# A change to a kernel

A Trainium2 kernel in raw Bass for eight cores. Each change is traced through the code before it is run; then its result is given, and at the end why.

## The inputs

From the reference program:

~~~python
kernel_name = 'mk_recurrent_d1_jaxref_1024_9f5075'
def setup_inputs(seed: int = 0):
    np.random.seed(seed)
    _w = jnp.asarray
    def _L0_attn_setup():
        import jax, jax.numpy as jnp
        import numpy as np
        DECAY_MIN = 0.9
        DECAY_MAX = 0.999
        def _reference_tuple_inner(x, Wq, Wk, Wv, Wo, bo, Wg, bg, decay_param):
            B, L, D = x.shape
            M = Wq.shape[1]
            decay = DECAY_MIN + jax.nn.sigmoid(decay_param) * (DECAY_MAX - DECAY_MIN)
            q = x @ Wq
            k = x @ Wk
            v = x @ Wv
            gates = jax.nn.sigmoid(x @ Wg + bg)[..., 0]
            S0 = jnp.zeros((B, M, M), x.dtype)
            def scan_fn(S, inp):
                q_t, k_t, v_t, g_t = inp
                gk = k_t * g_t[:, None]
                gv = v_t * g_t[:, None]
                S = decay * S + gk[:, :, None] * gv[:, None, :]
                out_t = jnp.einsum('bd,bde->be', q_t, S)
                return (S, out_t)
            S_final, outs = jax.lax.scan(scan_fn, S0, (q.transpose(1, 0, 2), k.transpose(1, 0, 2), v.transpose(1, 0, 2), gates.T))
            outs = outs.transpose(1, 0, 2)
            y = outs @ Wo + bo
            return (y, S_final)
        key = jax.random.key(seed)
        ks = jax.random.split(key, 6)
        B, L, D, M = (8, 4096, 1024, 64)
        s = 0.02
        return {'x': jax.random.normal(ks[0], (B, L, D), jnp.float32), 'Wq': jax.random.normal(ks[1], (D, M), jnp.float32) * s, 'Wk': jax.random.normal(ks[2], (D, M), jnp.float32) * s, 'Wv': jax.random.normal(ks[3], (D, M), jnp.float32) * s, 'Wo': jax.random.normal(ks[4], (M, D), jnp.float32) * s, 'bo': jnp.zeros((D,), jnp.float32), 'Wg': jax.random.normal(ks[5], (D, 1), jnp.float32) * s, 'bg': jnp.zeros((1,), jnp.float32), 'decay_param': jnp.full((1,), 0.5, jnp.float32)}
    _L0_attn_in = _L0_attn_setup()
    def _L0_ffn_setup():
        import jax, jax.numpy as jnp
        import numpy as np
        DIM = 1024
        HIDDEN = 3072
        SCALE = 1.0 / 127.0
        def _dequant(w_int, dtype):
            return w_int.astype(dtype) * jnp.asarray(SCALE, dtype)
        key = jax.random.key(seed)
        k_x, k_g, k_u, k_d = jax.random.split(key, 4)
        x = jax.random.normal(k_x, (4, 2048, DIM), dtype=jnp.float32)
        w_gate = jax.random.randint(k_g, (HIDDEN, DIM), -127, 128, dtype=jnp.int32)
        w_up = jax.random.randint(k_u, (HIDDEN, DIM), -127, 128, dtype=jnp.int32)
        w_down = jax.random.randint(k_d, (DIM, HIDDEN), -127, 128, dtype=jnp.int32)
        return {'x': x, 'w_gate': w_gate, 'w_up': w_up, 'w_down': w_down}
    _L0_ffn_in = _L0_ffn_setup()
    _d = {
        "L0_attn_x": _L0_attn_in["x"],
        "L0_attn_Wq": _L0_attn_in["Wq"],
        "L0_attn_Wk": _L0_attn_in["Wk"],
        "L0_attn_Wv": _L0_attn_in["Wv"],
        "L0_attn_Wo": _L0_attn_in["Wo"],
        "L0_attn_bo": _L0_attn_in["bo"],
        "L0_attn_Wg": _L0_attn_in["Wg"],
        "L0_attn_bg": _L0_attn_in["bg"],
        "L0_attn_decay_param": _L0_attn_in["decay_param"],
        "L0_ffn_w_gate": _L0_ffn_in["w_gate"],
        "L0_ffn_w_up": _L0_ffn_in["w_up"],
        "L0_ffn_w_down": _L0_ffn_in["w_down"],
    }
    _x0 = _d["L0_attn_x"]
    _d["L0_attn_x"] = jax.random.normal(jax.random.fold_in(jax.random.key(seed), 1), (4, 4096, 1024), dtype=_x0.dtype)
    del _x0
    return _d
~~~

## The kernel

This version passes the check below. Parts that the changes do not touch are left out, as marked.

~~~python
import numpy as np
import ml_dtypes
from contextlib import ExitStack
import concourse.bass as bass
import concourse.mybir as mybir
from concourse.bass_utils import run_bass_kernel_spmd
F32 = mybir.dt.float32
F16 = mybir.dt.float16
BF16 = mybir.dt.bfloat16
I32 = mybir.dt.int32
AF = mybir.ActivationFunctionType
OP = mybir.AluOpType
D = 1024
M = 64
H = 3072
N = 2048
NH = N // 2
NCH = N // 128
HCH = NCH // 2
NDC = D // 128
NHC = H // 128
WC = 194
NXS = 4
NGU = 5
NPAIR = NHC // 2
NCST = 64 + 192 + 4 + NCH + 2
QS = float(np.float32(1.0 / 127.0))
HS = 2.0 ** -7
EPS = 1e-5
DECAY_MIN, DECAY_MAX = 0.9, 0.999
SIDE = ("tr", "cw", "kvg", "qkT", "px", "S0", "score", "recur")
PLAIN = [(0, 0), (1, 0), (0, 1), (1, 1)]
DSEQ = [(0, 1), (0, 5), (0, 2), (0, 6), (1, 1), (0, 7), (0, 3), (0, 4), (1, 5), (1, 6), (1, 2), (1, 7), (1, 3), (1, 4)]
DSEQ += [(P, m) for P in range(2, 8) for m in (1, 5, 6, 2, 7, 3, 4)]
def down_stage(half, hooks, norms):
    out = []
    for k, (P, m) in enumerate(DSEQ[28 * half:28 * half + 28]):
        p = P % 4
        sums = lambda *which: [("SD", (P + 1, i)) for i in which] if p < 3 else []
        tail = lambda n: [("dres", (P, n)), ("dst", (P, n))]
        out.append(("dp", (P, m)))
        out += norms.get(k, [])
        behind = []
        if m == 1:
            out.append(("dB", P))
        elif m == 5:
            out.append(("dm5", P))
        elif m == 6:
            out.append(("addD", P))
            if p == 0:
                out += [("SD", (P, 4))] + [("TD", (half, 4, n)) for n in range(3)]
            else:
                out += sums(1, 2)
        elif m == 2:
            out += [("wo", (P, 0)), ("dsilu", (P, 0)), ("dfin", (P, 0))]
            if P != 4:
                behind = tail(0)
        elif m == 7:
            out += [("wo", (P, 1)), ("addM", P)]
            if p == 0:
                out += sums(1, 2)
            out += [("dsilu", (P, 1)), ("dfin", (P, 1))]
            behind = (tail(0) if P == 4 else []) + tail(1)
        elif m == 3:
            out += [("wo", (P, 2)), ("dsilu", (P, 2)), ("dfin", (P, 2))] + sums(3) + tail(2)
        else:
            out += [("tcopy_act", 0)] if P == 0 else []
            out += [("tcopy", 2)] if P == 2 else []
            out += [("dsilu", (P, 3)), ("dfin", (P, 3))] + sums(4) + tail(3)
            if P < 7:
                behind += [("res_load", 2 * P + 2), ("res_load", 2 * P + 3)]
            if P == 1:
                behind += [("tcopy", 1)]
        out += hooks.get(k, []) + behind
    return out
def stage_order():
    order = [("x_load", i) for i in range(8)]
    order += [("decay_0", 0), ("warm", 13), ("gate_load", 0), ("stats", 0), ("norm", 0), ("up_load", 0), ("tr", 0),
              ("warm", 6), ("stats", 1), ("norm", 1), ("tr", 1), ("warm", 3),
              ("stats", 2), ("norm", 2), ("wa_load", 0), ("ev", 0), ("tr", 2), ("warm", 8), ("ev", 1),
              ("stats", 3), ("norm", 3), ("gate_load", 1), ("tr", 3), ("warm", 4),
              ("ev", 2), ("stats", 4), ("norm", 4), ("up_load", 1), ("ev", 3), ("decay_1", 0), ("gate_load", 2)]
    order += [("gate", 0), ("plain", 0), ("up", 0), ("stats", 5), ("norm", 5), ("up_load", 2), ("tr", 4),
              ("stats", 6), ("norm", 6), ("gate_load", 3), ("tr", 5), ("kvg", 0), ("h", 0), ("ev", 4), ("kvg_ev", 0),
              ("kvg", 1), ("kvg", 2), ("tr", 6), ("stats", 7), ("norm", 7), ("up_load", 3), ("ev", 5),
              ("kvg_ev", 1), ("gate", 1), ("plain", 1), ("ev", 6), ("kvg_ev", 2), ("kvg", 3), ("tr", 7),
              ("ev", 7), ("kvg_ev", 3), ("up", 1), ("gate_load", 4), ("up_load", 4), ("px_load", 0)]
    order += [("gate", 2), ("plain", 2), ("up", 2), ("h", 1), ("TS_0", 1), ("h", 2), ("kvg", 4), ("kvg_ev", 4),
              ("px_load", 1)]
    order += [("gate", 3), ("plain", 3), ("up", 3), ("h", 3), ("TS_1", 1), ("kvg", 5), ("kvg_ev", 5),
              ("wd_load", 0), ("wd_load", 1), ("decay_2", 0)]
    slots = [[] for _ in range(4 * NPAIR)]
    slots[4] = [("kvg", 6), ("kvg_ev", 6), ("cw", 0)]
    slots[5] = [("kvg", 7), ("kvg_ev", 7)]
    slots[8] = [("gates_0", 0)]
    slots[10] = [("gates_1", 0)]
    slots[12] = [("kvs_v", 0)]
    slots[16] = [("kvs_k", 0)]
    slots[18] = [("zeros", 0)]
    for i in range(16):
        slots[max(4, 3 + 2 * i)].append(("px_sq", i))
        slots[5 + 2 * i].append(("px", i))
        if i % 2 == 1 and i // 2 + 2 < 8:
            slots[5 + 2 * i].append(("px_load", i // 2 + 2))
    for c in range(HCH):
        slots[10 + 2 * c].append(("qkT", c))
    slots[36] += [("px_gates_0", 0)]
    slots[37] += [("px_gates_1", 0)]
    slots[40] += [("px_gates_2", 0)]
    slots[41] += [("px_scale", 0)]
    slots[42] += [("px_scale", 1)]
    slots[43] += [("S0", 0)]
    slots[44] += [("res_load", 0), ("res_load", 1)]
    for n, pos in enumerate((34, 34, 35, 37, 39, 44)):
        slots[pos].append(("TD", (0, 1, n)))
    slots[45].append(("SD_early", (0, 1)))
    slots[46].append(("SD_early", (0, 2)))
    for k in range(5):
        slots[43 + k] += [("score", k), ("mask", k)]
        if k > 0:
            slots[43 + k].append(("recur", k - 1))
    for pos in range(4, 4 * NPAIR):
        order.append(("win", pos))
        order += slots[pos]
        order += [("wd_load", n) for n in range(2, 12) if 8 + (n - 2) * 7 // 3 == pos]
        order += [("wd_load", n) for n in range(12, NHC) if 30 + (n - 12) * 5 // 4 == pos]
    order += [("x_load", 8 + i) for i in range(NXS)]
    order += [("SD_late", (0, 1)), ("SD_late", (0, 2))] + [("TD", (0, 2, n)) for n in range(3)]
    order += [("SD", (0, 3))] + [("TD", (0, 3, n)) for n in range(3)]
    hooks = {0: [("recur", 4)], 1: [("score", 5), ("mask", 5)], 3: [("recur", 5)], 4: [("score", 6), ("mask", 6)],
             6: [("recur", 6), ("score", 7), ("mask", 7)], 8: [("recur", 7)]}
    hook = lambda k: hooks.setdefault(k, [])
    at = (7, 8, 9, 11, 12, 13, 15, 16)
    norms = {at[j] + 2: [("norm", 8 + j)] for j in range(1, 8)}
    for j in range(8):
        hook(at[j]).append(("stats", 8 + j))
    hook(8).append(("norm", 8))
    for j in range(8):
        if j < 4:
            hook(at[j] + 2).append(("x_load", 12 + j))
        hook(at[j] + 3).extend([("tr", 8 + j), ("ev", 8 + j)])
        hook(18 + j).extend([("kvg", 8 + j), ("kvg_ev", 8 + j)])
    hook(22).extend([("gu_pre", 24), ("gu_pre", 25)])
    hook(24).extend([("gu_pre", 26), ("gu_pre", 27), ("gu_pre", 28)])
    for i in range(4):
        hook(21 + i).append(("T_half", i))
    hook(26).extend([("S_half", 0), ("qkT", 8)])
    hook(27).extend([("S_half", 1), ("qkT", 9)])
    order += down_stage(0, hooks, norms)
    slots = [[] for _ in range(4 * NPAIR)]
    for c in range(2, HCH):
        slots[c].append(("qkT", 8 + c))
    slots[2].append(("gates_0", 1))
    slots[4].append(("gates_1", 1))
    slots[6].append(("kvs_v", 1))
    slots[7].append(("kvs_k", 1))
    for k in range(HCH):
        slots[12 + 3 * k] += [("score", 8 + k), ("mask", 8 + k)]
        slots[14 + 3 * k] += [("recur", 8 + k)]
    slots[40].append(("SD_early", (4, 1)))
    slots[44] += [("SD_early", (4, 2)), ("TD", (1, 2, 0))]
    slots[45].append(("TD", (1, 2, 1)))
    slots[46].append(("TD", (1, 2, 2)))
    for pos in range(4 * NPAIR):
        order += [("win", 4 * NPAIR + pos)] + slots[pos]
    order += [("SD_late", (4, 1)), ("SD_late", (4, 2))] + [("TD", (1, 2, n)) for n in range(3, 6)]
    order += [("SD", (4, 3))] + [("TD", (1, 3, n)) for n in range(3)]
    order += down_stage(1, {}, {})
    return order
def build_nc():
    nc = bass.Bass("TRN2", target_bir_lowering=False)
    xpfm = nc.dram_tensor("xpfm", [8, 128, NDC * 256], F32, kind="ExternalInput").ap()
    xtm = nc.dram_tensor("xtm", [N, D], F32, kind="ExternalInput").ap()
    wall = nc.dram_tensor("wall", [128, NDC * WC], F32, kind="ExternalInput").ap()
    wob = nc.dram_tensor("wob", [M + 1, D], F32, kind="ExternalInput").ap()
    wgu = nc.dram_tensor("wgu", [NHC, 128, 2048], I32, kind="ExternalInput").ap()
    wdt = nc.dram_tensor("wdt", [NHC, 128, 1024], I32, kind="ExternalInput").ap()
    cst = nc.dram_tensor("cst", [128, NCST], F32, kind="ExternalInput").ap()
    out = nc.dram_tensor("out", [N, D], F32, kind="ExternalOutput").ap()
    order = stage_order()
    with ExitStack() as stack:
        E_ = stack.enter_context
        sb = lambda name, shape, dt: E_(nc.sbuf_tensor(name, shape, dt))
# ... lines 184 to 192 left out
        wa = sb("wa", [128, NDC * WC], BF16)
        wo = sb("wo", [M + 1, D], BF16)
        qkv = sb("qkv", [128, HCH * 192], BF16)
        kvs = sb("kvs", [128, HCH * 128 + 64], BF16)
        kvp = sb("kvp", [128, NCH * 128], BF16)
        qkT = sb("qkT", [128, HCH * 256], BF16)
        outsa = sb("outsa", [M + 1, NH], BF16)
        pt = [sb(f"pt{i}", [128, 128], BF16) for i in range(2)]
        S_bf = [sb(f"S_bf{i}", [128, 128], BF16) for i in range(2)]
# ... lines 202 to 235 left out
        bank = [E_(nc.psum_tensor(f"bank{i}", [128, 512], F32)) for i in range(8)]
        W_A, W_B, W_D = bank[4:6], bank[0:2], bank[2:4]
        sem = lambda name: E_(nc.semaphore(name))
# ... lines 239 to 254 left out
        pe_S0 = sem("pe_S0")
        pe_score = sem("pe_score")
        pe_recur = sem("pe_recur")
        pe_gate = sem("pe_gate")
        pe_up = sem("pe_up")
        pe_m1 = sem("pe_m1")
        pe_m2 = sem("pe_m2")
        pe_m3 = sem("pe_m3")
        pe_m4 = sem("pe_m4")
        pe_m5 = sem("pe_m5")
        pe_m6 = sem("pe_m6")
        pe_m7 = sem("pe_m7")
        pe_wo = sem("pe_wo")
        pe_dprod = sem("pe_dprod")
        act_norm = sem("act_norm")
        act_xnT = sem("act_xnT")
        act_qkT = sem("act_qkT")
        act_pxsq = sem("act_pxsq")
        act_silu = sem("act_silu")
        act_seed = sem("act_seed")
        act_final = sem("act_final")
        act_dseed = sem("act_dseed")
        dve_const = sem("dve_const")
        dve_dcy = sem("dve_dcy")
        dve_cw = sem("dve_cw")
        dve_bst = sem("dve_bst")
        dve_mv = sem("dve_mv")
        dve_ve = sem("dve_ve")
        dve_xnT = sem("dve_xnT")
        dve_kvg = sem("dve_kvg")
        dve_zn = sem("dve_zn")
# ... lines 286 to 294 left out
        dve_mask = sem("dve_mask")
        dve_state = sem("dve_state")
        dve_T = sem("dve_T")
        dve_S = sem("dve_S")
# ... lines 299 to 306 left out
        pool_pw = sem("pool_pw")
        pool_rs = sem("pool_rs")
        pool_nb = sem("pool_nb")
        pool_e = sem("pool_e")
        pool_prs = sem("pool_prs")
        pool_pe = sem("pool_pe")
        pool_res = sem("pool_res")
        pool_zero = sem("pool_zero")
        def x_tile(i):
            if 4 <= i < 8:
                return wd[:, (i + 4) * 2048:(i + 5) * 2048].bitcast(F32)
            return xs[i % NXS][:]
        def x_landed(i):
            return (ld_x[i], 16) if i < 8 else (ld_x[i % NXS], 16 * (i // NXS))
        def xnT_by_act(i):
            return i in (1, 6) or i >= 8
        def xnT_done(i):
            if xnT_by_act(i):
                return act_xnT, sum(xnT_by_act(j) for j in range(i + 1))
            return dve_xnT, sum(not xnT_by_act(j) for j in range(i + 1))
        def read_out(stage, i):
            if stage == "tr":
                return xnT_done(i)
            sem_of = {"cw": dve_cw, "kvg": dve_kvg, "qkT": act_qkT, "px": dve_px, "S0": dve_S0,
                      "score": dve_mask, "recur": dve_state}
            return sem_of[stage], i + 1
        side_bank, side_free, at = {}, {}, [None, None]
        for n, unit in enumerate(u for u in order if u[0] in SIDE and not (u[0] == "tr" and u[1] < 8)):
            side_bank[unit] = bank[6 + n % 2]
            if at[n % 2]:
                side_free[unit] = read_out(*at[n % 2])
            at[n % 2] = unit
        for i in range(8):
            side_bank["tr", i] = bank[2 + i if i < 4 else 4 + i % 2]
        def gu_loads(idx):
            return 16 * (idx // NGU + 1)
        def hcols(hc, n0, n):
            return slice(hc * NH + n0, hc * NH + n0 + n)
        DGROUP = ((0, 0), (1, 1), (0, 1), (1, 0))
        def dprod(P, m):
            return DSEQ.index((P, m)) + 1
        spare = [SD_home[0][:, 1536:2048], SD_home[1][:, 1536:2048], S_w[1][:, 512:1024], S_w[3][:, 512:1024]]
        def TD_home(half, i, d, n):
# ... lines 350 to 357 left out
            if i == 2:
                return gu[(3 + d // 4) % NGU][:, d % 4 * 512:(d % 4 + n) * 512]
            if i == 3 or d < 4:
                c = d if i == 3 else 12 + d
                return xnT[:, c * 512:(c + n) * 512]
            return gu[d // 4][:, d % 4 * 512:(d % 4 + n) * 512]
        def TD_copy(i, d):
            return bass.AP(hT, 2 * d * NH + (i - 2) * 256, [[NHC * NH, 128], [NH, 2], [1, 256]])
        def TD_copied(P, i):
            return (i == 2 and P in (2, 3)) or (i in (3, 4) and P == 3)
        def wd_cols(hc, dh, n):
            if n == 1:
                return wd[:, hc * 1024 + dh * 512:hc * 1024 + dh * 512 + 512]
            return bass.AP(wd, hc * 1024 + dh * 512, [[NHC * 1024, 128], [1024, n], [1, 512]])
        def td_done(half, i):
            return ((6, 9, 12, 15), (6, 21, 24, 27))[half][i - 1]
        def sd_done(P, i):
            return 18 * (P // 4) + 4 * (P % 4) + 2 + i
        def SD_chunks(i, d, n):
            if i < 3:
                return SD_home[i - 1][:, d * 128:(d + n) * 128]
            return S_w[(2 if i == 3 else 0) + d // 8][:, d % 8 * 128:(d % 8 + n) * 128]
        def res_added(f):
            return (pool_res, f + 1) if f < 16 else (dve_res, f - 15)
        D_A, D_B, D_D = bank[4:6], bank[0], bank[2]
        D_WO = [bank[1], bank[3], bank[1], bank[3]]
        block = stack.enter_context(nc.Block())
        @block.tensor
        def _(pe):
            def gate(k):
                hc, nh = PLAIN[k]
                if nh == 0:
                    pe.wait_ge(ld_gate[hc % NGU], gu_loads(hc))
                if hc == 0:
                    pe.wait_ge(*xnT_done((1, 6)[nh]))
                    pe.wait_ge(*xnT_done(nh * 4 + 3))
                if k >= 3:
                    pe.wait_ge(act_silu, k - 2)
                    pe.wait_ge(dve_h, k - 2)
                for dc in range(NDC):
                    mm = pe.matmul(out=bank[2 * (k % 3)][:], lhsT=gu[hc % NGU][:, dc * 128:(dc + 1) * 128],
                                   rhs=xnT[:, dc * NH + nh * 512:dc * NH + nh * 512 + 512],
                                   start=(dc == 0), stop=(dc == NDC - 1))
                mm.then_inc(pe_gate, 1)
            def up(k):
                hc, nh = PLAIN[k]
                if nh == 0:
                    pe.wait_ge(ld_up[hc % NGU], gu_loads(hc))
                for dc in range(NDC):
                    mm = pe.matmul(out=bank[2 * (k % 3) + 1][:],
                                   lhsT=gu[hc % NGU][:, 1024 + dc * 128:1024 + (dc + 1) * 128],
                                   rhs=xnT[:, dc * NH + nh * 512:dc * NH + nh * 512 + 512],
                                   start=(dc == 0), stop=(dc == NDC - 1))
                mm.then_inc(pe_up, 1)
            def product(out, weight, moving, start):
                for d in range(4):
                    mm = pe.matmul(out=out[:], lhsT=weight(d), rhs=moving(d), start=(start and d == 0),
                                   stop=(d == 3), skip_group_check=True)
                return mm
            def win(k):
# ... lines 418 to 420 left out
                A = lambda m, r, c: lambda d: buf[r - 1][:, m * 1024 + (4 * c - 4 + d) * 128:
                                                         m * 1024 + (4 * c - 3 + d) * 128]
                B = lambda r, c: lambda d: xnT[:, (4 * r - 4 + d) * NH + (c - 1) * 512:
                                               (4 * r - 4 + d) * NH + c * 512]
                S = lambda i, m: lambda d: S_w[i - 1][:, m * 512 + d * 128:m * 512 + (d + 1) * 128]
                T = lambda i: lambda d: T_w[i - 1][:, d * 512:(d + 1) * 512]
# ... lines 427 to 462 left out
                    product(W_D[1], S(4, 1), B(2, 2), False).then_inc(pe_m3, 1)
                    pe.wait_ge(dve_add, 4 * w + 4)
                    product(W_A[1], A(1, 2, 2), T(4), False).then_inc(pe_m4, 1)
            def dproduct(out, h, w, start, d0=0, d1=12):
                for d in range(d0, d1):
                    mm = pe.matmul(out=out[:], lhsT=h(d), rhs=w(d), start=(start and d == 0),
                                   stop=(d == 11), skip_group_check=True)
                return mm
            def wo_product(P, n):
                r, dh = DGROUP[n]
                f, c = 4 * P + n, 2 * P + r
                if f == 0:
                    pe.wait_ge(ld_wo, 16)
                if f >= 2:
                    pe.wait_ge(dve_sg, f - 1)
                pe.wait_ge(dve_state, c + 1)
                pe.matmul(out=D_WO[n][:], lhsT=outsa[:, c % 8 * 128:(c % 8 + 1) * 128],
                          rhs=wo[:, dh * 512:(dh + 1) * 512], start=True, stop=True).then_inc(pe_wo, 1)
            def dp(P, m):
                half, p = P // 4, P % 4
                hblk = lambda r, c: lambda d: hT[:, hcols(12 * (c - 1) + d, (2 * p + r - 1) * 128, 128)]
                wblk = lambda r: lambda d: wd_cols(12 * (r - 1) + d, r - 1, 1)
                B21 = lambda d: wd_cols(12 + d, 0, 1)
                sums = lambda i: lambda d: SD_chunks(i, d, 1)
                tsum = lambda i: lambda d: TD_copy(i, d) if TD_copied(P, i) else TD_home(half, i, d, 1)
                A = D_A[p % 2]
                if m == 1:
                    if p == 0:
                        pe.wait_ge(act_silu, 4 * NPAIR * (half + 1))
                    elif p >= 2:
                        pe.wait_ge(act_final, 4 * P - 4)
                    if P == 0:
                        pe.wait_ge(ld_wd[0], 16 * 12)
                        pe.wait_ge(ld_wd[1], 16 * 12)
                    mm = dproduct(A, hblk(1, 1), wblk(1), True)
                elif m == 5:
                    if p == 0:
                        pe.wait_ge(dve_h, 4 * NPAIR * (half + 1))
                        pe.wait_ge(dve_TD, td_done(half, 1))
                    else:
                        pe.wait_ge(act_final, 4 * P - 1)
                    pe.wait_ge(dve_SD, sd_done(P, 1))
                    mm = dproduct(D_D, sums(1), tsum(1), True)
                elif m == 6:
                    pe.wait_ge(act_dseed, 2 * P + 1)
                    if p == 0:
                        pe.wait_ge(dve_TD, td_done(half, 2))
                    elif P == 2:
                        pe.wait_ge(ld_tc[0], 16)
                    pe.wait_ge(dve_SD, sd_done(P, 2))
                    mm = dproduct(A, sums(2), tsum(2), False)
                elif m == 2:
                    pe.wait_ge(act_dseed, 2 * P + 1)
                    mm = dproduct(D_B, hblk(1, 2), B21, False)
                elif m == 7:
                    pe.wait_ge(dve_dadd, 2 * P + 1)
                    if p == 0:
                        pe.wait_ge(dve_TD, td_done(half, 3))
                    elif P == 3:
                        pe.wait_ge(ld_tc[1], 16 * 6)
                    pe.wait_ge(dve_SD, sd_done(P, 3))
                    mm = dproduct(A, sums(3), tsum(3), False)
                elif m == 3:
                    pe.wait_ge(dve_SD, sd_done(P, 4))
                    mm = dproduct(D_D, sums(4), wblk(2), False)
                else:
                    pe.wait_ge(dve_dadd, 2 * P + 2)
                    if p == 0:
                        pe.wait_ge(dve_TD, td_done(half, 4))
                    elif P == 3:
                        pe.wait_ge(ld_tc[2], 16 * 3)
                    dproduct(A, hblk(2, 2), tsum(4), False, 0, 6)
                    wo_product(P, 3)
                    mm = dproduct(A, hblk(2, 2), tsum(4), False, 6, 12)
                mm.then_inc(pe_dprod, 1)
            pe.wait_ge(ld_const, 16)
            for stage, i in order:
                ps = side_bank.get((stage, i))
                if (stage, i) in side_free:
                    pe.wait_ge(*side_free[stage, i])
                if stage == "warm":
                    for n in range(i):
                        pe.matmul(out=bank[7][:, 0:384], lhsT=idb, rhs=kbf, start=True, stop=True)
                elif stage == "tr":
                    if 4 <= i < 8:
                        pe.wait_ge(*xnT_done(i - 2))
                    pe.wait_ge(act_norm, i + 1)
                    for dc in range(NDC):
                        mm = pe.transpose(out=ps.bitcast(F16)[:, dc * 128:(dc + 1) * 128],
                                          in_=xnt[i % 2][:, dc * 128:(dc + 1) * 128],
                                          identity=id16)
                    mm.then_inc(pe_tr, 1)
                elif stage == "cw":
                    for dc in range(NDC):
                        mm = pe.matmul(out=ps[:, 0:129], lhsT=mean_w,
                                       rhs=wa[:, dc * WC:dc * WC + 129],
                                       start=(dc == 0), stop=(dc == NDC - 1))
                    mm.then_inc(pe_cw, 1)
                elif stage == "kvg":
                    if i == 0:
                        pe.wait_ge(ld_wa, 16)
                    pe.wait_ge(*xnT_done(i))
                    for dc in range(NDC):
                        c0 = dc * NH + (i % 8) * 128
                        mm = pe.matmul(out=ps[:, 0:WC], lhsT=xnT[:, c0:c0 + 128],
                                       rhs=wa[:, dc * WC:(dc + 1) * WC],
                                       start=(dc == 0), stop=(dc == NDC - 1))
                    mm.then_inc(pe_kvg, 1)
                elif stage == "qkT":
                    c = i % 8
                    pe.wait_ge(dve_kvg, i + 1)
                    pe.transpose(out=ps.bitcast(BF16)[:, 0:128],
                                 in_=qkv[:, c * 192:c * 192 + 128], identity=idb)
                    pe.transpose(out=ps.bitcast(BF16)[:, 128:256], in_=qkv[:, c * 192 + 64:(c + 1) * 192],
                                 identity=idb).then_inc(pe_qkT, 1)
                elif stage == "px":
# ... lines 579 to 581 left out
                    for dc in range(NDC):
                        pe.matmul(out=ps[:, 0:130], lhsT=xp[t % 2][:, c0 + dc * 128:c0 + (dc + 1) * 128],
                                  rhs=wa[:, dc * WC:dc * WC + 130],
                                  start=(dc == 0), stop=(dc == NDC - 1))
                    pe.wait_ge(act_pxsq, i + 1)
                    for dc in range(NDC):
                        mm = pe.matmul(out=ps[:, 130:131], lhsT=xpsq[i % 2][:, dc * 128:(dc + 1) * 128],
                                       rhs=wa[:, 129:130],
                                       start=(dc == 0), stop=(dc == NDC - 1))
                    mm.then_inc(pe_px, 1)
                elif stage == "S0":
                    pe.wait_ge(dve_kvp, 2)
                    for cc in range(NCH):
                        mm = pe.matmul(out=ps[:, 0:M], lhsT=kvp[:, cc * 128:(cc + 1) * 128],
                                       rhs=kvp[:, cc * 128 + 64:(cc + 1) * 128],
                                       start=(cc == 0), stop=(cc == NCH - 1))
# ... lines 598 to 606 left out
                elif stage == "recur":
# ... lines 608 to 613 left out
                    else:
                        pe.wait_ge(dve_state, i)
                    pe.matmul(out=ps[:, 0:128], lhsT=kvs[:, c * 128 + 64:(c + 1) * 128 + 64], rhs=pt[i % 2][:],
                              start=True, stop=False)
                    pe.matmul(out=ps[:, 0:128], lhsT=S_bf[i % 2][:],
                              rhs=qkT[:, c * 256:c * 256 + 128], start=False, stop=True)
                    pe.matmul(out=ps[:, 128:192], lhsT=kvs[:, c * 128:(c + 1) * 128],
                              rhs=kvs[:, c * 128 + 64:(c + 1) * 128],
                              start=True, stop=True).then_inc(pe_recur, 1)
                elif stage == "gate":
                    gate(i)
# ... lines 625 to 633 left out
        def _(v):
            def B_blk(r, c):
                return bass.AP(xnT, (4 * r - 4) * NH + (c - 1) * 512, [[NDC * NH, 128], [NH, 4], [1, 512]])
            def A_blk(g, r, c):
                return bass.AP(gu[(2 * g + r - 1) % NGU], (4 * c - 4) * 128,
                               [[2048, 128], [1024, 2], [1, 512]])
            def wait_weights(g, r):
                idx = 2 * g + r - 1
                v.wait_ge(ld_gate[idx % NGU], gu_loads(idx))
                v.wait_ge(ld_up[idx % NGU], gu_loads(idx))
            def S1(g):
                wait_weights(g, 1)
                wait_weights(g, 2)
                v.tensor_tensor(out=S_w[0][:], in0=A_blk(g, 2, 1), in1=A_blk(g, 2, 2),
                                op=OP.add).then_inc(dve_S, 1)
            def S2(g):
                v.wait_ge(dve_S, 4 * (g - 1) + 1)
                v.tensor_tensor(out=S_w[1][:], in0=S_w[0][:], in1=A_blk(g, 1, 1),
                                op=OP.subtract).then_inc(dve_S, 1)
            def S3(g):
                v.tensor_tensor(out=S_w[2][:], in0=A_blk(g, 1, 1), in1=A_blk(g, 2, 1),
                                op=OP.subtract).then_inc(dve_S, 1)
            def S4(g):
                v.wait_ge(dve_S, 4 * (g - 1) + 2)
                v.tensor_tensor(out=S_w[3][:], in0=A_blk(g, 1, 2), in1=S_w[1][:],
                                op=OP.subtract).then_inc(dve_S, 1)
            def h_of(g, r, c, up, silu):
                v.scalar_tensor_tensor(out=hT[:, hcols((2 * g + r - 1) % NHC, (c - 1) * 512, 512)],
                                       in0=up, scalar=QS * HS, in1=silu, op0=OP.mult,
                                       op1=OP.mult).then_inc(dve_h, 1)
            def h_blk(P, r, c, d, n):
                return bass.AP(hT, (12 * (c - 1) + d) * NH + (2 * (P % 4) + r - 1) * 128,
                               [[NHC * NH, 128], [NH, n], [1, 128]])
            def SD_1(P, d, n):
                v.tensor_tensor(out=SD_chunks(1, d, n), in0=h_blk(P, 2, 1, d, n), in1=h_blk(P, 2, 2, d, n),
                                op=OP.add).then_inc(dve_SD, 1)
            def SD_2(P, d, n):
                v.tensor_tensor(out=SD_chunks(2, d, n), in0=SD_chunks(1, d, n), in1=h_blk(P, 1, 1, d, n),
                                op=OP.subtract).then_inc(dve_SD, 1)
            def SD_3(P):
                for d, n in ((0, 8), (8, 4)):
                    op = v.tensor_tensor(out=SD_chunks(3, d, n), in0=h_blk(P, 1, 1, d, n), in1=h_blk(P, 2, 1, d, n),
                                         op=OP.subtract)
                op.then_inc(dve_SD, 1)
            def SD_4(P):
                v.wait_ge(dve_SD, sd_done(P, 2))
                for d, n in ((0, 8), (8, 4)):
                    op = v.tensor_tensor(out=SD_chunks(4, d, n), in0=h_blk(P, 1, 2, d, n), in1=SD_chunks(2, d, n),
                                         op=OP.subtract)
                op.then_inc(dve_SD, 1)
# ... lines 684 to 732 left out
            def add_C12(P):
                v.wait_ge(act_dseed, 2 * P + 2)
                v.wait_ge(pe_dprod, dprod(P, 6))
                v.tensor_tensor(out=D_D[:], in0=D_A[P % 2][:], in1=m5[P % 2][:], op=OP.add).then_inc(dve_dadd, 1)
            def add_C22(P):
                v.wait_ge(pe_dprod, dprod(P, 7))
                v.tensor_tensor(out=m5[P % 2][:], in0=D_A[P % 2][:], in1=m5[P % 2][:],
                                op=OP.add).then_inc(dve_dadd, 1)
            def dfin(P, n):
                r, dh = DGROUP[n]
                f, chunk, cols = 4 * P + n, 2 * P + r, slice(dh * 512, (dh + 1) * 512)
                v.wait_ge(act_final, f + 1)
                v.wait_ge(pe_wo, f + 1)
                v.tensor_tensor(out=sg[f % 3], in0=sg[f % 3], in1=D_WO[n][:], op=OP.mult).then_inc(dve_sg, 1)
                if P >= 4:
                    v.wait_ge(ld_res[r], 16 * (chunk // 2 + 1))
                    v.wait_ge(dve_sg, f + 1)
                    v.tensor_tensor(out=xr[r][:, cols], in0=sg[f % 3], in1=xr[r][:, cols],
                                    op=OP.add).then_inc(dve_res, 1)
            def T_sum(half, i):
                out, in0, in1 = ((T_w[0], B_blk(1, 2), B_blk(1, 1)), (T_w[1], B_blk(2, 2), T_w[0]),
                                 (T_w[2], B_blk(2, 2), B_blk(1, 2)), (T_w[3], B_blk(2, 1), T_w[1]))[i]
                if i in (1, 3):
                    v.wait_ge(dve_T, 4 * half + (1 if i == 1 else 2))
                v.tensor_tensor(out=out, in0=in0, in1=in1, op=OP.subtract).then_inc(dve_T, 1)
# ... lines 758 to 760 left out
            for stage, i in order:
# ... lines 762 to 772 left out
                elif stage == "ev" and not xnT_by_act(i):
                    v.wait_ge(pe_tr, i + 1)
                    v.tensor_copy(out=bass.AP(xnT, (i % 8) * 128, [[NDC * NH, 128], [NH, NDC], [1, 128]]),
                                  in_=side_bank["tr", i].bitcast(F16)[:]).then_inc(dve_xnT, 1)
                elif stage == "decay_1":
                    v.wait_ge(pool_dec, 1)
# ... lines 779 to 786 left out
                elif stage == "cw":
                    v.wait_ge(pe_cw, 1)
                    v.tensor_copy(out=cwn[:], in_=ps[:, 0:129]).then_inc(dve_cw, 1)
                elif stage == "kvg_ev":
                    c, ps = i % 8, side_bank["kvg", i]
# ... lines 792 to 827 left out
                elif stage == "px":
                    v.wait_ge(pe_px, i + 1)
                    if i == 0:
                        v.wait_ge(dve_cw, 1)
                    v.tensor_copy(out=su[:, 2 * i:2 * i + 2], in_=ps[:, 129:131]).then_inc(dve_su, 1)
                    v.wait_ge(dve_su, i + 1)
                    v.scalar_tensor_tensor(out=kvp[:, i * 128:(i + 1) * 128], in0=cwn[:, 0:128],
# ... lines 835 to 839 left out
                elif stage == "px_gates_0":
                    sums = bass.AP(su, 0, [[2 * NCH, 128], [2, NCH]])
                    squares = bass.AP(su, 1, [[2 * NCH, 128], [2, NCH]])
                    v.wait_ge(dve_px, NCH)
                    v.tensor_scalar(out=t16[0][:], in0=sums, scalar1=1.0 / D, scalar2=None,
                                    op0=OP.mult).then_inc(dve_pstep, 1)
                    v.wait_ge(dve_pstep, 1)
# ... lines 847 to 879 left out
                    v_half = bass.AP(kvp, 1024 * i + 64, [[NCH * 128, 128], [128, 8], [1, 64]])
                    v.tensor_tensor(out=v_half, in0=v_half,
                                    in1=bass.AP(t16[5], 8 * i, [[NCH, 128], [1, 8], [0, 64]]),
                                    op=OP.mult).then_inc(dve_kvp, 1)
                elif stage == "S0":
                    v.wait_ge(pe_S0, 1)
                    v.wait_ge(pool_zero, 4)
                    v.tensor_copy(out=S_bf[0][0:M, 0:M], in_=ps[0:M, 0:M]).then_inc(dve_S0, 1)
                elif stage == "mask":
                    v.wait_ge(pe_score, i + 1)
                    v.scalar_tensor_tensor(out=pt[i % 2][:], in0=side_bank["score", i][:, 0:128],
                                           scalar=gd8[:, i:i + 1], in1=tril,
                                           op0=OP.mult, op1=OP.mult).then_inc(dve_mask, 1)
                elif stage == "recur":
                    v.wait_ge(pe_recur, i + 1)
                    c = i % 8
                    if i >= 8:
                        v.wait_ge(pe_wo, i - 7)
                    v.tensor_copy(out=outsa[0:M, c * 128:(c + 1) * 128], in_=ps[0:M, 0:128])
                    v.scalar_tensor_tensor(out=S_bf[1 - i % 2][0:M, 0:M], in0=S_bf[i % 2][0:M, 0:M],
                                           scalar=pw[0:M, 3:4], in1=ps[0:M, 128:192],
                                           op0=OP.mult, op1=OP.add).then_inc(dve_state, 1)
                elif stage == "h":
                    hc, nh = PLAIN[i]
                    v.wait_ge(act_silu, i + 1)
                    v.wait_ge(pe_up, i + 1)
                    v.scalar_tensor_tensor(out=hT[:, hcols(hc, nh * 512, 512)],
                                           in0=bank[2 * (i % 3) + 1][:], scalar=QS * HS,
                                           in1=sg[i % 2], op0=OP.mult,
                                           op1=OP.mult).then_inc(dve_h, 1)
                elif stage == "TS_0":
                    v.wait_ge(*xnT_done(6))
                    v.wait_ge(*xnT_done(7))
                    T_sum(0, 0)
                    S1(i)
# ... lines 915 to 921 left out
                elif stage == "T_half":
                    if i == 0:
                        v.wait_ge(pe_m4, 2 * (NPAIR - 1))
                        v.wait_ge(*xnT_done(15))
                    T_sum(1, i)
                elif stage == "S_half":
# ... lines 928 to 1002 left out
        def _(s):
            def dsilu(P, n):
                f = 4 * P + n
                if n == 1:
                    s.wait_ge(dve_dadd, 2 * P + 2)
                else:
                    s.wait_ge(pe_dprod, dprod(P, (2, 0, 3, 4)[n]))
                if f >= 3:
                    s.wait_ge(*res_added(f - 3))
                s.activation(out=sg[f % 3], in_=(D_B, m5[P % 2], D_D, D_A[P % 2])[n][:], func=AF.Silu,
                             scale=QS / HS).then_inc(act_final, 1)
# ... lines 1014 to 1016 left out
            for stage, i in order:
                ps = side_bank.get((stage, i))
                if stage == "norm":
# ... lines 1020 to 1022 left out
                    s.activation(out=xnt[i % 2], in_=x_tile(i), func=AF.Identity,
                                 scale=rs[:, i:i + 1], bias=nb[:, i:i + 1]).then_inc(act_norm, 1)
                elif stage == "ev" and xnT_by_act(i):
                    s.wait_ge(pe_tr, i + 1)
                    if i == 8:
                        s.wait_ge(pe_dprod, dprod(1, 6))
                        s.wait_ge(ld_tc[0], 16)
                    s.activation(out=bass.AP(xnT, (i % 8) * 128, [[NDC * NH, 128], [NH, NDC], [1, 128]]),
                                 in_=side_bank["tr", i].bitcast(F16)[:], func=AF.Copy).then_inc(act_xnT, 1)
                elif stage == "qkT":
                    c = i % 8
                    s.wait_ge(pe_qkT, i + 1)
                    s.activation(out=qkT[0:M, c * 256:(c + 1) * 256], in_=ps.bitcast(BF16)[0:M, 0:256],
                                 func=AF.Copy).then_inc(act_qkT, 1)
                elif stage == "px_sq":
                    t = i // 2
# ... lines 1039 to 1042 left out
                    s.activation(out=xpsq[i % 2], in_=xp[t % 2][:, i % 2 * 1024:i % 2 * 1024 + 1024],
                                 func=AF.Square).then_inc(act_pxsq, 1)
                elif stage == "plain":
                    s.wait_ge(pe_gate, i + 1)
                    if i >= 2:
                        s.wait_ge(dve_h, i - 1)
                    s.activation(out=sg[i % 2], in_=bank[2 * (i % 3)][:], func=AF.Silu,
                                 scale=QS).then_inc(act_silu, 1)
                elif stage == "win":
                    g, q = i // 4, i % 4
                    w = g - 1
                    if q == 0:
                        for m in range(2):
# ... lines 1056 to 1058 left out
                            s.activation(out=W_B[m][:], in_=W_A[m][:],
                                         func=AF.Copy).then_inc(act_seed, 1)
                            s.wait_ge(pe_m5, 2 * w + m + 1)
                            s.activation(out=m5[m][:], in_=W_D[m][:],
                                         func=AF.Copy).then_inc(act_seed, 1)
                    elif q == 1:
                        if g == NPAIR:
                            s.wait_ge(*res_added(15))
                        s.wait_ge(pe_m2, 2 * w + 1)
                        s.activation(out=sg[0], in_=W_B[0][:], func=AF.Silu,
                                     scale=QS).then_inc(act_silu, 1)
                    elif q == 2:
                        s.wait_ge(dve_add, 4 * w + 3)
                        s.activation(out=sg[1], in_=m5[0][:], func=AF.Silu,
                                     scale=QS).then_inc(act_silu, 1)
                        s.wait_ge(pe_m3, 2 * w + 1)
                        s.activation(out=sg[2], in_=W_D[0][:], func=AF.Silu,
                                     scale=QS).then_inc(act_silu, 1)
                    else:
                        s.wait_ge(pe_m4, 2 * w + 1)
                        s.activation(out=sg[0], in_=W_A[0][:], func=AF.Silu,
                                     scale=QS).then_inc(act_silu, 1)
                elif stage == "dB":
                    s.wait_ge(pe_dprod, dprod(i, 1))
                    if i > 0:
                        s.wait_ge(act_final, 4 * i - 3)
                    s.activation(out=D_B[:], in_=D_A[i % 2][:], func=AF.Copy).then_inc(act_dseed, 1)
                elif stage == "dm5":
                    s.wait_ge(pe_dprod, dprod(i, 5))
                    s.activation(out=m5[i % 2][:], in_=D_D[:], func=AF.Copy).then_inc(act_dseed, 1)
                elif stage == "dsilu":
                    dsilu(*i)
                elif stage == "x_load" and i >= 12:
                    s.wait_ge(act_norm, i - NXS + 1)
                    s.dma_start(out=x_tile(i), in_=xtm[i * 128:(i + 1) * 128, :]).then_inc(x_landed(i)[0], 16)
                elif stage == "tcopy_act":
                    s.wait_ge(pe_dprod, dprod(0, 4))
                    s.dma_start(out=bass.AP(hT, 0, [[NHC * NH, 128], [NH, 24], [1, 256]]),
                                in_=TD_home(0, 2, 0, 12)).then_inc(ld_tc[0], 16)
        @block.gpsimd
        def _(g):
            def load_gate(idx):
                g.dma_start(out=gu[idx % NGU][:, 0:1024],
                            in_=wgu[idx % NHC][:, 0:1024]).then_inc(ld_gate[idx % NGU], 16)
            def load_up(idx):
                g.dma_start(out=gu[idx % NGU][:, 1024:2048],
                            in_=wgu[idx % NHC][:, 1024:2048]).then_inc(ld_up[idx % NGU], 16)
            for stage, i in order:
                if stage == "gate_load":
                    if i == 0:
                        g.wait_ge(ld_x[0], 16)
                    load_gate(i)
                elif stage == "up_load":
                    load_up(i)
                elif stage == "wa_load":
                    g.dma_start(out=wa[:], in_=wall).then_inc(ld_wa, 16)
                elif stage == "decay_0":
                    g.wait_ge(ld_const, 16)
                    g.wait_ge(dve_const, 1)
                    g.tensor_tensor(out=dtmp[0][:], in0=econst[:], in1=decb,
                                    op=OP.pow).then_inc(pool_dec, 1)
                elif stage == "decay_1":
                    g.wait_ge(dve_dcy, 3)
                    g.tensor_tensor(out=pw[:, 0:4], in0=bass.AP(dcy, 0, [[1, 128], [0, 4]]),
# ... lines 1123 to 1126 left out
                elif stage == "zeros":
# ... lines 1128 to 1132 left out
                    g.wait_ge(pool_zero, 4)
                elif stage == "stats":
                    g.wait_ge(dve_ve, i + 1)
                    g.tensor_tensor(out=rs[:, i:i + 1], in0=ve[:, i:i + 1], in1=mhalf[:],
# ... lines 1137 to 1158 left out
                elif stage == "wd_load":
                    if i == 0:
                        g.dma_start(out=wo[:], in_=wob).then_inc(ld_wo, 16)
                    if i == 16:
                        g.wait_ge(act_norm, 8)
# ... lines 1164 to 1227 left out
_CACHE = {}
def _get_nc():
    if "nc" not in _CACHE:
        nc = build_nc()
        nc.finalize()
        _CACHE["nc"] = nc
    return _CACHE["nc"]
# ... lines 1235 to 1278 left out
    for core in range(8):
# ... lines 1280 to 1302 left out
    for core in range(8):
# ... lines 1304 to 1307 left out
~~~

## The check

Each version is built for the chip and then run in the instruction-level simulator with its race detector on. The run must end, and the outputs must be finite and agree with the reference within bounds. A version can fail by a data race, a semaphore race, a deadlock, NaN or inf, wrong values, a read of memory that it has not written, or a refusal by the build. The simulator fills memory that was never written with NaN and refuses most reads of bytes that still belong to an earlier tile. The race detector takes semaphore waits and drains, with what follows from them, as order. Queue order serves between TensorE's matmuls and transposes, except in the row-tile case below; on another engine it does not order a compute instruction's write after an earlier compute instruction's read, whatever the distance. It also counts as data races, when nothing orders them, two engines on one PSUM bank and 32-partition quadrant, reads included; two matmuls from different row tiles of one tiling mode into one bank and quadrant; and two Pool instructions in which different Q7 cores both read or both write the same 16 partitions, the cores being counted from each operand's start partition. A wait on an engine's compute instruction covers its earlier compute instructions. Most reads of SBUF or PSUM bytes last written under another tensor's name are refused, padding included.

## Change 1, to the kernel above

~~~diff
--- before.py
+++ after.py
@@ -62,7 +62,11 @@
             out += [("dsilu", (P, 1)), ("dfin", (P, 1))]
             behind = (tail(0) if P == 4 else []) + tail(1)
         elif m == 3:
-            out += [("wo", (P, 2)), ("dsilu", (P, 2)), ("dfin", (P, 2))] + sums(3) + tail(2)
+            out += [("wo", (P, 2)), ("dsilu", (P, 2)), ("dfin", (P, 2))] + sums(3)
+            if P == 1:
+                behind = tail(2)
+            else:
+                out += tail(2)
         else:
             out += [("tcopy_act", 0)] if P == 0 else []
             out += [("tcopy", 2)] if P == 2 else []
@@ -75,11 +79,11 @@
     return out
 def stage_order():
     order = [("x_load", i) for i in range(8)]
-    order += [("decay_0", 0), ("warm", 13), ("gate_load", 0), ("stats", 0), ("norm", 0), ("up_load", 0), ("tr", 0),
-              ("warm", 6), ("stats", 1), ("norm", 1), ("tr", 1), ("warm", 3),
-              ("stats", 2), ("norm", 2), ("wa_load", 0), ("ev", 0), ("tr", 2), ("warm", 8), ("ev", 1),
-              ("stats", 3), ("norm", 3), ("gate_load", 1), ("tr", 3), ("warm", 4),
-              ("ev", 2), ("stats", 4), ("norm", 4), ("up_load", 1), ("ev", 3), ("decay_1", 0), ("gate_load", 2)]
+    order += [("decay_0", 0), ("warm", 13), ("gate_load", 0), ("up_load", 0), ("stats", 0), ("norm", 0), ("tr", 0),
+              ("warm", 6), ("stats", 1), ("norm", 1), ("tr", 1), ("warm", 3), ("ev", 0),
+              ("stats", 2), ("norm", 2), ("wa_load", 0), ("tr", 2), ("warm", 8),
+              ("stats", 3), ("norm", 3), ("ev", 1), ("gate_load", 1), ("tr", 3), ("warm", 4),
+              ("ev", 2), ("ev", 3), ("stats", 4), ("norm", 4), ("up_load", 1), ("decay_1", 0), ("gate_load", 2)]
     order += [("gate", 0), ("plain", 0), ("up", 0), ("stats", 5), ("norm", 5), ("up_load", 2), ("tr", 4),
               ("stats", 6), ("norm", 6), ("gate_load", 3), ("tr", 5), ("kvg", 0), ("h", 0), ("ev", 4), ("kvg_ev", 0),
               ("kvg", 1), ("kvg", 2), ("tr", 6), ("stats", 7), ("norm", 7), ("up_load", 3), ("ev", 5),
@@ -111,7 +115,7 @@
     slots[42] += [("px_scale", 1)]
     slots[43] += [("S0", 0)]
     slots[44] += [("res_load", 0), ("res_load", 1)]
-    for n, pos in enumerate((34, 34, 35, 37, 39, 44)):
+    for n, pos in enumerate((33, 33, 34, 34, 39, 44)):
         slots[pos].append(("TD", (0, 1, n)))
     slots[45].append(("SD_early", (0, 1)))
     slots[46].append(("SD_early", (0, 2)))
@@ -141,7 +145,7 @@
         hook(at[j] + 3).extend([("tr", 8 + j), ("ev", 8 + j)])
         hook(18 + j).extend([("kvg", 8 + j), ("kvg_ev", 8 + j)])
     hook(22).extend([("gu_pre", 24), ("gu_pre", 25)])
-    hook(24).extend([("gu_pre", 26), ("gu_pre", 27), ("gu_pre", 28)])
+    hook(26).extend([("gu_pre", 26), ("gu_pre", 27), ("gu_pre", 28)])
     for i in range(4):
         hook(21 + i).append(("T_half", i))
     hook(26).extend([("S_half", 0), ("qkT", 8)])
@@ -267,6 +271,7 @@
         pe_wo = sem("pe_wo")
         pe_dprod = sem("pe_dprod")
         act_norm = sem("act_norm")
+        act_outs = sem("act_outs")
         act_xnT = sem("act_xnT")
         act_qkT = sem("act_qkT")
         act_pxsq = sem("act_pxsq")
@@ -319,7 +324,7 @@
         def x_landed(i):
             return (ld_x[i], 16) if i < 8 else (ld_x[i % NXS], 16 * (i // NXS))
         def xnT_by_act(i):
-            return i in (1, 6) or i >= 8
+            return i in (0, 3, 6) or i >= 8
         def xnT_done(i):
             if xnT_by_act(i):
                 return act_xnT, sum(xnT_by_act(j) for j in range(i + 1))
@@ -389,7 +394,7 @@
                 if nh == 0:
                     pe.wait_ge(ld_gate[hc % NGU], gu_loads(hc))
                 if hc == 0:
-                    pe.wait_ge(*xnT_done((1, 6)[nh]))
+                    pe.wait_ge(*xnT_done((2, 6)[nh]))
                     pe.wait_ge(*xnT_done(nh * 4 + 3))
                 if k >= 3:
                     pe.wait_ge(act_silu, k - 2)
@@ -475,7 +480,7 @@
                     pe.wait_ge(ld_wo, 16)
                 if f >= 2:
                     pe.wait_ge(dve_sg, f - 1)
-                pe.wait_ge(dve_state, c + 1)
+                pe.wait_ge(act_outs, c + 1)
                 pe.matmul(out=D_WO[n][:], lhsT=outsa[:, c % 8 * 128:(c % 8 + 1) * 128],
                           rhs=wo[:, dh * 512:(dh + 1) * 512], start=True, stop=True).then_inc(pe_wo, 1)
             def dp(P, m):
@@ -540,6 +545,8 @@
                 ps = side_bank.get((stage, i))
                 if (stage, i) in side_free:
                     pe.wait_ge(*side_free[stage, i])
+                    if side_free[stage, i][0] is dve_state:
+                        pe.wait_ge(act_outs, side_free[stage, i][1])
                 if stage == "warm":
                     for n in range(i):
                         pe.matmul(out=bank[7][:, 0:384], lhsT=idb, rhs=kbf, start=True, stop=True)
@@ -892,10 +899,6 @@
                                            op0=OP.mult, op1=OP.mult).then_inc(dve_mask, 1)
                 elif stage == "recur":
                     v.wait_ge(pe_recur, i + 1)
-                    c = i % 8
-                    if i >= 8:
-                        v.wait_ge(pe_wo, i - 7)
-                    v.tensor_copy(out=outsa[0:M, c * 128:(c + 1) * 128], in_=ps[0:M, 0:128])
                     v.scalar_tensor_tensor(out=S_bf[1 - i % 2][0:M, 0:M], in0=S_bf[i % 2][0:M, 0:M],
                                            scalar=pw[0:M, 3:4], in1=ps[0:M, 128:192],
                                            op0=OP.mult, op1=OP.add).then_inc(dve_state, 1)
@@ -1078,6 +1081,13 @@
                         s.wait_ge(pe_m4, 2 * w + 1)
                         s.activation(out=sg[0], in_=W_A[0][:], func=AF.Silu,
                                      scale=QS).then_inc(act_silu, 1)
+                elif stage == "recur":
+                    c = i % 8
+                    s.wait_ge(pe_recur, i + 1)
+                    if i >= 8:
+                        s.wait_ge(pe_wo, i - 7)
+                    s.activation(out=outsa[0:M, c * 128:(c + 1) * 128], in_=ps[0:M, 0:128],
+                                 func=AF.Copy).then_inc(act_outs, 1)
                 elif stage == "dB":
                     s.wait_ge(pe_dprod, dprod(i, 1))
                     if i > 0:
~~~

### Trace

1. The diff, hunk by hunk.
- `down_stage`, m == 3: for P == 1, `tail(2)` (dres, dst of (1,2)) moves behind the hooks.
- Prologue: `up_load 0` earlier, `ev 0` before `stats 2`, `ev 1` after `norm 3`, `ev 3` before `stats 4`.
- TD (0,1,n) slots become 33, 33, 34, 34, 39, 44.
- `gu_pre` 26 to 28 move from hook 24 to hook 26.
- New semaphore `act_outs`.
- `xnT_by_act`: (1, 6) becomes (0, 3, 6); counts of `act_xnT` and `dve_xnT` change.
- `gate`: first wait on chunk 2 instead of 1.
- `wo_product` waits on `act_outs` instead of `dve_state`.
- PE: an added `act_outs` wait when a side bank was last used by `recur`.
- VectorE `recur`: the copy into `outsa` and the `pe_wo` wait are removed.
- ScalarE `recur`: new copy from `ps[0:M, 0:128]` into `outsa`; `ps` is bank[6] or bank[7].

2. The xnT counts. With ACT on 0, 3, 6 and 8 up: `xnT_done` gives 0 → (act_xnT,1), 1 → (dve_xnT,1), 2 → (dve_xnT,2), 3 → (act_xnT,2), 4 → (dve,3), 5 → (dve,4), 6 → (act,3), 7 → (dve,5), 8 → (act,4), 15 → (act,11). The order issues ev 0, 1, 2, 3, 4, 5, 6, 7 ascending, so the counts match each engine's queue.

3. Does `gate(0)` see chunks 0 to 3? It waits `xnT_done(2)` = (dve_xnT,2), covering 1 and 2, and `xnT_done(3)` = (act_xnT,2), covering 0 and 3. `gate(1)` has nh = 0 and follows. `gate(2)` (hc 0, nh 1) waits (act_xnT,3) and (dve_xnT,5), covering 4 to 7. Both halves are complete before use.

4. Do the prologue banks get overwritten before the transposes are read out? tr 0 to 3 use bank[2] to bank[5]. `gate(0)` and `up(0)` write banks 0 and 1. tr 4 uses bank[4] after `xnT_done(2)`; tr 5 uses bank[5] after `xnT_done(3)`; tr 6 and tr 7 wait on ev 4 and ev 5. `gate(1)` writes bank[2] after gate(0)'s waits covered ev 0. `gate(2)` writes bank[4] after (act_xnT,3), which is ev 6; `up(2)` writes bank[5] after (dve_xnT,5), which is ev 7. Each reuse has its wait.

5. Can the new prologue order cycle? ACT queue: norm 0, norm 1, ev 0, norm 2, norm 3, ev 3, norm 4. ev 0 waits `pe_tr` ≥ 1, and tr 0 needs `act_norm` ≥ 1, already earlier. ev 3 waits `pe_tr` ≥ 4, and tr 3 needs `act_norm` ≥ 4 from norm 3, earlier in the queue. DVE: stats 3, ev 1, ev 2, stats 4; ev 2 needs tr 2, which needs norm 2. Each printed wait points to an earlier unit of `order`. The waits of `norm` (lines 1020 to 1022) are left out.

6. The recur bank, writers. PE writes `out=ps[:, 0:128]` twice and then `out=ps[:, 128:192]` with `.then_inc(pe_recur, 1)`. A bank is `[128, 512]` F32, so columns 0 to 191 lie in one 2 KiB bank.

7. The recur bank, readers before the change. VectorE alone read it, first `in_=ps[0:M, 0:128]`, then `in1=ps[0:M, 128:192]`, both in one queue.

8. The readers after the change. VectorE: `v.wait_ge(pe_recur, i + 1)`, then `in1=ps[0:M, 128:192]`. ScalarE: `s.wait_ge(pe_recur, i + 1)`, then `in_=ps[0:M, 0:128]`. On ScalarE `ps = side_bank.get((stage, i))`; VectorE's loop head is left out, but it read `ps` for the same PE output before, so it is the same bank. M = 64, so both reads cover partitions 0 to 63, quadrants 0 and 1.

9. Does anything order these two reads? For i = 0 (slot 44) both wait `pe_recur` ≥ 1 only. The ScalarE stage has no wait on `dve_state`; the VectorE stage has no wait on `act_outs`. The printed waits on `act_outs` are both on PE.

10. Could an indirect chain order them? For the ScalarE copy of recur 0 to follow the VectorE state update of recur 0, the copy or an earlier ScalarE instruction would have to wait, directly or through other engines, on something at or after that update in VectorE's queue. The ScalarE neighbour before it is `("win", 44)` (g = 11, q = 0), whose printed wait is on `pe_m5`, an earlier unit of `order`. In the other direction VectorE's neighbour is `mask 1`, waiting `pe_score` ≥ 2. The side-bank sequence runs S0, score 0, score 1, recur 0, score 2, recur 1: score 1 is issued before recur 0 on PE and waits for the readout of S0, not for `act_outs`. Neither read follows from the other.

11. Middle and last trips. Recur 1 takes the bank of recur 0: PE waits (dve_state,1) and (act_outs,1), which orders the overwrite, and then both readers again start from `pe_recur` ≥ 2. For i = 8 ScalarE adds `pe_wo` ≥ 1, and for i = 15 `pe_wo` ≥ 8; these products belong to the first down stage and say nothing about the VectorE read of the same recur. All sixteen trips hold the unordered pair.

12. Is a read against a read a fault? The Trainium skill, page "PSUM — Partial Sum Buffer", states that two different engines on one bank and quadrant collide, a ScalarE read with a VectorE read included, and whether or not the columns are disjoint. The check counts the same case as a data race, reads included. Columns 0:128 against 128:192 therefore do not separate the accesses.

13. `outsa`. `wo_product` for chunk c waits `act_outs` ≥ c + 1, the count after recur c on ScalarE, so the read follows the write. For the overwrite at i = 8 to 15, `pe_wo` ≥ i − 7 is carried over with the copy. Group order is r = 0, 1, 0, 1, so chunk 0 is last read at f = 2 (`pe_wo` = 3), above i − 7 = 1. The gap closes transitively: ScalarE's earlier dsilu (7,3) waits `res_added(28)`, and recur 8 follows matmuls issued after every first-half wo product, through `pe_recur` ≥ 9. The operand is legal: PSUM fp32 read, bf16 write to SBUF.

14. Deadlock from `act_outs`? wo (0,0) at k = 2 needs recur 0, wo (1,1) at k = 11 needs recur 3, wo (3,1) needs recur 7 from hook 8. Every needed increment stands earlier in `order`.

15. Remaining moves. The bodies of TD, dres, dst and `gu_pre` are left out, so the shifts to slot 33, to hook 26 and behind the k = 12 hooks cannot be judged from printed lines. TD indices n stay ascending, which keeps `td_done` counts intact. Hook 26 lists `gu_pre` 26 to 28 ahead of `S_half 0`, so the loads still precede their users.

16. Weighing. The unordered ScalarE and VectorE reads of the recur bank, quadrants 0 and 1, have no semaphore between them on any schedule, and first occur at recur 0 in slot 44. The earlier printed changes close at steps 3 to 5; the unseen TD and `gu_pre` moves are at most possible faults. The forecast is a data race reported as a PSUM bank conflict on bank[6] or bank[7].

Verdict before the run: it fails with a data race (chance of passing: 3 in 100).

### Result

The version failed with a data race.

~~~text
PsumBankConflict: PSUM bank conflict (core 0): DVE READ(bank6) and the earlier Activation READ(bank6) both use PSUM bank 6, partitions 0-31, and nothing orders them: the earlier instruction is Activation instruction #126 and engine DVE is only synchronized with Activation instructions through #121.
Prior Instruction I-5215 : ACT Activation out=[dt.bfloat16@outsa_set:[[1024, 64], [1, 128]]] in=[dt.float32@bank6_set:[[512, 64], [1, 128]], 0, 1, 0] func=ActivationFunctionType.Copy  update:S[act_outs]++1
Current Instruction I-4013 : DVE TensorScalarPtr out=[dt.bfloat16@S_bf1_set:[[128, 64], [1, 64]]] in=[dt.bfloat16@S_bf0_set:[[128, 64], [1, 64]], dt.float32@pw_set+3:[[20, 64], [1, 1]], dt.float32@bank6_set+128:[[512, 64], [1, 64]]] op0=AluOpType.mult reverse0=False op1=AluOpType.add reverse1=False apply_transpose=False is_tensor_scalar_addr=False is_scalar_tensor_tensor=True is_tensor_tensor_scan=False negate_second_output=False  update:S[dve_state]++1
~~~

## Trying a fix

Steps 8 to 11 found this fault. The Activation READ(bank6) with `update:S[act_outs]++1` is the ScalarE `recur` copy of `ps[0:M, 0:128]`; the DVE READ(bank6) with `update:S[dve_state]++1` reads columns 128:192. DVE knows Activation only through #121, not #126. One read must wait for the other in every trip; making the copy wait on `dve_state` keeps it off VectorE and adds no wait to the state update.

~~~diff
--- before.py
+++ after.py
@@ -1085,4 +1085,5 @@
                     c = i % 8
                     s.wait_ge(pe_recur, i + 1)
+                    s.wait_ge(dve_state, i + 1)
                     if i >= 8:
                         s.wait_ge(pe_wo, i - 7)
~~~

State update i raises `dve_state` to i + 1 before copy i reads the bank, and PE waits for `act_outs` before it reuses the bank, so all sixteen pairs are ordered. The update needs only `pe_recur` and units earlier in `order`, so no cycle shows. The run passed the moved TD sums on VectorE before its message. What remains is a fault hidden in the later moves of `tail(2)` or `gu_pre`, whose bodies are left out. Chance of passing: 88 in 100.

The patched version passed the check.

The pass confirms that the added wait orders the two reads in the simulator; the patched version was not run on a chip. The patch cures the fault and keeps the copy on ScalarE. It gives up the overlap of the copy with the state update in each trip. That the moved TD sums had run on VectorE before the message rests on left-out lines. The other hunks were tested only together, and the printed code shows no further place to mend.

## Why change 1 failed

The deciding rule stands in the check and in the Trainium skill, page "PSUM — Partial Sum Buffer": two engines may not use one bank and 32-partition quadrant at once, reads and disjoint columns included.

Before the change VectorE alone read the `recur` bank, in one queue, and PE waited for `dve_state` before it reused the bank.

A chip would be harmed whenever the reads overlap: that page reports a collision error with status 1004 and wrong data for colliding readers (not run for this kernel).

The trace in hindsight. The forecast was right. Steps 8, 9 and 12 decided it. Step 13 is false in "ScalarE's earlier dsilu (7,3) waits `res_added(28)`": dsilu (7,3) lies in the second down stage, after recur 8. The earlier one is dsilu (3,3), f = 15, waiting `res_added(12)`. The step's other argument, through `pe_recur` ≥ 9, holds.

Step 16 left the bank open. Before recur 0 stand 36 side units (8 kvg, 1 cw, 16 px, 8 qkT, S0, 2 score), so `bank[6 + n % 2]` is bank 6. Of step 11's "All sixteen trips" the message shows one; the others follow from the code. Steps 5, 8, 10 and 15 rested partly on left-out lines.

The trace named no second fault. The patched version keeps the prologue, TD, `gu_pre` and `tail(2)` moves, and its pass clears step 15's doubts in the simulator only.

To carry over. When one read of a PSUM result moves to another engine, list every remaining reader of that bank and quadrant and look for an order between the two engines, given by a direct wait or by a chain of waits through other engines. A shared wait on the producing matmul and disjoint columns do not separate them.
